# Attention block, Vector engine schedule: layer-norm statistics computed one step earlier and the last V evacuation moved into the next step

A Trainium2 kernel in raw Bass, reviewed for correctness before it was run.

## The reference

~~~python
import numpy as np
import jax
import jax.numpy as jnp
def _softmax(x, axis=-1):
    return jax.nn.softmax(x, axis=axis)
def _gelu(x):
    return jax.nn.gelu(x, approximate=True)
def _silu(x):
    return jax.nn.silu(x)
def _sigmoid(x):
    return jax.nn.sigmoid(x)
def _layernorm(x, axis=-1, eps=1e-05):
    m = jnp.mean(x, axis=axis, keepdims=True)
    v = jnp.var(x, axis=axis, keepdims=True)
    return (x - m) / jnp.sqrt(v + eps)
def _scatter_add(tgt, idx, src, axis=0):
    return tgt.at[idx].add(src)
def _segment_sum(src, seg, n):
    return jax.ops.segment_sum(src, seg, n)
kernel_name = 'mk_seq_preln_d1_jaxref_r4_31269d'
def setup_inputs(seed: int=0):
    np.random.seed(seed)
    _w = jnp.asarray
    def _L0_attn_setup():
        import jax, jax.numpy as jnp
        import numpy as np
        HIDDEN = 1024
        NUM_HEADS = 32
        HEAD_DIM = HIDDEN // NUM_HEADS
        def _fp8_roundtrip(x):
            return x.astype(jnp.float8_e4m3fn).astype(jnp.float32)
        key = jax.random.key(seed)
        ks = jax.random.split(key, 10)
        B, S = (2, 1024)
        hidden_states = jax.random.normal(ks[0], (B, S, HIDDEN), dtype=jnp.float32)
        scale = 0.02
        def lin(kw, kb):
            w = jax.random.normal(kw, (HIDDEN, HIDDEN), dtype=jnp.float32) * scale
            b = jax.random.normal(kb, (HIDDEN,), dtype=jnp.float32) * scale
            return (w, b)
        wq, bq = lin(ks[1], ks[2])
        wk, bk = lin(ks[3], ks[4])
        wv, bv = lin(ks[5], ks[6])
        wl, bl = lin(ks[7], ks[8])
        wq, bq = (_fp8_roundtrip(wq), _fp8_roundtrip(bq))
        wk, bk = (_fp8_roundtrip(wk), _fp8_roundtrip(bk))
        wv, bv = (_fp8_roundtrip(wv), _fp8_roundtrip(bv))
        return {'hidden_states': hidden_states, 'wq': wq, 'bq': bq, 'wk': wk, 'bk': bk, 'wv': wv, 'bv': bv, 'wl': wl, 'bl': bl}
    _L0_attn_in = _L0_attn_setup()
    def _L0_ffn_setup():
        import jax, jax.numpy as jnp
        import numpy as np
        NF4_CODE = jnp.array([-1.0, -0.6961928009986877, -0.5250730514526367, -0.39491748809814453, -0.28444138169288635, -0.18477343022823334, -0.09105003625154495, 0.0, 0.07958029955625534, 0.16093020141124725, 0.24611230194568634, 0.33791524171829224, 0.44070982933044434, 0.5626170039176941, 0.7229568362236023, 1.0], dtype=jnp.float32)
        BLOCKSIZE = 64
        def nf4_quant_dequant(w):
            shape = w.shape
            flat = w.reshape(-1, BLOCKSIZE)
            absmax = jnp.max(jnp.abs(flat), axis=1, keepdims=True)
            normalized = flat / jnp.where(absmax == 0, 1.0, absmax)
            bounds = (NF4_CODE[:-1] + NF4_CODE[1:]) * 0.5
            idx = jnp.searchsorted(bounds, normalized)
            return (NF4_CODE[idx] * absmax).reshape(shape)
        key = jax.random.key(seed)
        k1, k2, k3, kx = jax.random.split(key, 4)
        D, H = (1024, 2752)
        scale = 0.02
        w1 = jax.random.normal(k1, (H, D), jnp.float32) * scale
        w2 = jax.random.normal(k2, (H, D), jnp.float32) * scale
        w3 = jax.random.normal(k3, (D, H), jnp.float32) * scale
        x = jax.random.normal(kx, (2, 512, D), jnp.float32)
        return {'x': x, 'w1': w1, 'w2': w2, 'w3': w3}
    _L0_ffn_in = _L0_ffn_setup()
    _d = {'L0_attn_hidden_states': _L0_attn_in['hidden_states'], 'L0_attn_wq': _L0_attn_in['wq'], 'L0_attn_bq': _L0_attn_in['bq'], 'L0_attn_wk': _L0_attn_in['wk'], 'L0_attn_bk': _L0_attn_in['bk'], 'L0_attn_wv': _L0_attn_in['wv'], 'L0_attn_bv': _L0_attn_in['bv'], 'L0_attn_wl': _L0_attn_in['wl'], 'L0_attn_bl': _L0_attn_in['bl'], 'L0_ffn_w1': _L0_ffn_in['w1'], 'L0_ffn_w2': _L0_ffn_in['w2'], 'L0_ffn_w3': _L0_ffn_in['w3']}
    _x0 = _d['L0_attn_hidden_states']
    _d['L0_attn_hidden_states'] = jax.random.normal(jax.random.fold_in(jax.random.key(seed), 1), (1, 2048, 1024), dtype=_x0.dtype)
    del _x0
    return _d
def reference(L0_attn_hidden_states, L0_attn_wq, L0_attn_bq, L0_attn_wk, L0_attn_bk, L0_attn_wv, L0_attn_bv, L0_attn_wl, L0_attn_bl, L0_ffn_w1, L0_ffn_w2, L0_ffn_w3):
    def _L0_attn_ref(hidden_states, wq, bq, wk, bk, wv, bv, wl, bl):
        import jax, jax.numpy as jnp
        import numpy as np
        HIDDEN = 1024
        NUM_HEADS = 32
        HEAD_DIM = HIDDEN // NUM_HEADS
        def _fp8_roundtrip(x):
            return x.astype(jnp.float8_e4m3fn).astype(jnp.float32)
        B, S, E = hidden_states.shape
        H, D = (NUM_HEADS, HEAD_DIM)
        q = (hidden_states @ wq.T + bq).reshape(B, S, H, D)
        k = (hidden_states @ wk.T + bk).reshape(B, S, H, D)
        v = (hidden_states @ wv.T + bv).reshape(B, S, H, D)
        latent = hidden_states @ wl.T + bl
        scores = jnp.einsum('bshd,bstd->bsht', q, k) / np.sqrt(D).astype(np.float32)
        probs = jax.nn.softmax(scores, axis=-1)
        context = jnp.einsum('bsht,bstd->bshd', probs, v).reshape(B, S, E)
        return context
    def _L0_ffn_ref(x, w1, w2, w3):
        import jax, jax.numpy as jnp
        import numpy as np
        NF4_CODE = jnp.array([-1.0, -0.6961928009986877, -0.5250730514526367, -0.39491748809814453, -0.28444138169288635, -0.18477343022823334, -0.09105003625154495, 0.0, 0.07958029955625534, 0.16093020141124725, 0.24611230194568634, 0.33791524171829224, 0.44070982933044434, 0.5626170039176941, 0.7229568362236023, 1.0], dtype=jnp.float32)
        BLOCKSIZE = 64
        def nf4_quant_dequant(w):
            shape = w.shape
            flat = w.reshape(-1, BLOCKSIZE)
            absmax = jnp.max(jnp.abs(flat), axis=1, keepdims=True)
            normalized = flat / jnp.where(absmax == 0, 1.0, absmax)
            bounds = (NF4_CODE[:-1] + NF4_CODE[1:]) * 0.5
            idx = jnp.searchsorted(bounds, normalized)
            return (NF4_CODE[idx] * absmax).reshape(shape)
        dq1 = nf4_quant_dequant(w1)
        dq2 = nf4_quant_dequant(w2)
        dq3 = nf4_quant_dequant(w3)
        gate = jnp.einsum('bsd,hd->bsh', x, dq1)
        up = jnp.einsum('bsd,hd->bsh', x, dq2)
        h = jax.nn.silu(gate) * up
        return jnp.einsum('bsh,dh->bsd', h, dq3)
    x = L0_attn_hidden_states
    x = x + _L0_attn_ref(_layernorm(x, axis=-1), L0_attn_wq, L0_attn_bq, L0_attn_wk, L0_attn_bk, L0_attn_wv, L0_attn_bv, L0_attn_wl, L0_attn_bl)
    x = x + _L0_ffn_ref(_layernorm(x, axis=-1), L0_ffn_w1, L0_ffn_w2, L0_ffn_w3)
    return x
_drawn_inputs = setup_inputs
def setup_inputs(seed=0):
    import zlib
    import numpy as np
    out = dict(_drawn_inputs(seed))
    spreads = {}
    factors = {'L0_attn_bq': 32.693, 'L0_attn_bk': 22.291, 'L0_attn_bv': 8.0}
    for name, (base, spread) in spreads.items():
        noise = np.random.default_rng([zlib.crc32(name.encode()), seed]).standard_normal(out[name].shape)
        drawn = base * np.exp(spread * noise) if base else spread * noise
        out[name] = jnp.asarray(drawn.astype(out[name].dtype))
    for name, factor in factors.items():
        out[name] = (out[name] * factor).astype(out[name].dtype)
    return out
~~~

## The kernel before

This version passed the check below.

Parts that the change does not touch are left out, as marked.

~~~python
from contextlib import ExitStack
import numpy as np
import concourse.bass as bass
from concourse import mybir
F32 = mybir.dt.float32
F16 = mybir.dt.float16
I32 = mybir.dt.int32
I8 = mybir.dt.int8
ALU = mybir.AluOpType
ACT = mybir.ActivationFunctionType
AX = mybir.AxisListType
ALL_MAX = bass.bass_isa.ReduceOp.max
P = 128
QUAD = 32
BANK = 512
EPS = 1e-5
X_SCALE = 2.0 ** 10
TINY = 2.0 ** -60
EXPONENT_BITS = 0x7F800000
BLOCK = 64
NF4 = np.array([-1.0, -0.6961928009986877, -0.5250730514526367, -0.39491748809814453,
                -0.28444138169288635, -0.18477343022823334, -0.09105003625154495, 0.0,
# ... lines 23 to 25 left out
LEVELS = len(NF4) - 1
BOUNDS = (NF4[:-1] + NF4[1:]) * np.float32(0.5)
def strict_compare(bound):
# ... lines 29 to 31 left out
    for k in range(2000):
        scale = np.float32(1.0 + k * 2.0 ** -23)
        bias = np.float32(np.float64(scale) * middle)
        off = abs(np.float64(bias) / np.float64(scale) - middle)
        if best is None or off < best[0]:
            best = (off, float(scale), -float(bias))
    return best[1], best[2]
COMPARE = [strict_compare(b) for b in BOUNDS]
GRID = 2.0 ** 25
HALF_STEP = [float(np.round((np.float64(NF4[i + 1]) - np.float64(NF4[i])) / 2 * GRID) / GRID)
             for i in range(LEVELS)]
SIGN_RING = 5
# ... lines 44 to 53 left out
def layer(nc, x, wq, bq, wk, bk, wv, bv, w1, w2, w3, out):
    TOK, E = x.shape[-2:]
    FF = w1.shape[0]
    HD = QUAD
    HEADS = E // HD
    C = E // P
    T = TOK // P
    SB = TOK // BANK
    FT = FF // P
    REST = FF - FT * P
    NB = E // BLOCK
    HALVES = E // BANK
    GROUP = 2
    UNITS = 3 * (FT + 1)
    x_dram = x.rearrange("a s e -> (a s) e")
    x1_dram = nc.dram_tensor("x1", [TOK, E], F32).ap()
    x2_hi_dram = nc.dram_tensor("x2_hi_dram", [TOK, E], F16).ap()
    x2_lo_dram = nc.dram_tensor("x2_lo_dram", [TOK, E], F16).ap()
    with ExitStack() as whole:
        def sem(name):
            return whole.enter_context(nc.semaphore(name))
        def keep(name, shape, dt=F32):
            return whole.enter_context(nc.sbuf_tensor(name, shape, dt))
        bank = whole.enter_context(nc.psum_tensor("bank", [P, 8, BANK], F32))
# ... lines 78 to 98 left out
def attention(nc, g):
    C, T, E, NB, FT, REST, HEADS, HD, HALVES = (g[k] for k in "C T E NB FT REST HEADS HD HALVES".split())
# ... lines 101 to 110 left out
    with ExitStack() as mine:
        def sb(name, shape, dt=F32):
            return mine.enter_context(nc.sbuf_tensor(name, shape, dt))
# ... lines 114 to 122 left out
        RING = 4
        FILLS = C * 2
        with nc.sbuf_tensor("w_raw", [P, 3, C, E], F32) as w_raw, nc.Block() as block:
# ... lines 126 to 194 left out
        x_nat = sb("x_nat", [P, 2, E])
        x_res = sb("x_res", [P, E])
        xT_hi = sb("xT_hi", [P, 2, C, P], F16)
        xT_lo = sb("xT_lo", [P, 2, C, P], F16)
        x2_hi = sb("x2_hi", [P, C, P], F16)
        x2_lo = sb("x2_lo", [P, C, P], F16)
        qkv = sb("qkv", [P, 3, E])
        qT = sb("qT", [P, QUAD, HEADS])
        kT = sb("kT", [P, QUAD, HEADS])
        vT = sb("vT", [P, QUAD, HD])
        q_diag = sb("q_diag", [P, QUAD, P])
        p_diag = sb("p_diag", [P, QUAD, P])
        probs = sb("probs", [P, QUAD, HEADS])
        flipped = sb("flipped", [P, E])
        ff_raw = sb("ff_raw", [P, E])
        stats2 = sb("stats2", [P, 2, 6])
        mean_var2 = sb("mean_var2", [P, 2])
        var_eps2 = sb("var_eps2", [P, 1])
        rstd2 = sb("rstd2", [P, 1])
        bias_in = sem("bias_in")
        diag_zero = sem("diag_zero")
        x_in = [sem("x_in0"), sem("x_in1")]
        res_in = sem("res_in")
        var_ready = sem("var_ready")
        rstd_ready = sem("rstd_ready")
        normed = sem("normed")
        x_turned = sem("x_turned")
        x_hi_done = sem("x_hi_done")
        x_lo_done = sem("x_lo_done")
        projected = sem("projected")
        evacuated = sem("evacuated")
        q_ready = sem("q_ready")
        q_placed = sem("q_placed")
        k_ready = sem("k_ready")
        v_ready = sem("v_ready")
        scores_done = sem("scores_done")
        centered = sem("centered")
        exp_done = sem("exp_done")
        p_ready = sem("p_ready")
        p_placed = sem("p_placed")
        context_done = sem("context_done")
        ctx_ready = sem("ctx_ready")
        res_done = sem("res_done")
        x1_out = sem("x1_out")
        var2_ready = sem("var2_ready")
        rstd2_ready = sem("rstd2_ready")
        normed2 = sem("normed2")
        x2_turned = sem("x2_turned")
        x2_hi_done = sem("x2_hi_done")
        x2_lo_done = sem("x2_lo_done")
        x2_out = sem("x2_out")
        ff_in = sem("ff_in")
        held = sem("held")
        absmax_done = sem("absmax_done")
        PROJ_RING = 4
        mixing = bank[:, 4:6].rearrange("p b n -> p (b n)")
        scores = mixing.rearrange("p (t h) -> p t h", h=HEADS)
        context = mixing.rearrange("p (t d) -> p t d", d=HD)
        TURN = 6
        quadrants = [slice(a * QUAD, (a + 1) * QUAD) for a in range(P // QUAD)]
        LOOP = (T - 4) // 2
        MARKS = 8
        def all_steps(eng, step):
            step(0, 0, None, attend=False, end=False)
            step(1, 1, None, end=False)
            with eng.Fori(0, LOOP) as it:
                for u in range(2):
                    step(it * 2 + 2 + u, u, it)
            step(T - 2, 0, None)
            step(T - 1, 1, None, normalize=False)
            step(T, 0, None, project=False, normalize=False)
            step(T + 1, 1, None, project=False, normalize=False, attend=False)
        IN_LOOP = (5, 4)
        assert FT == 2 + 3 * LOOP + 1 and REST
        def looks(n, u, it):
            if it is not None:
                places = [u * IN_LOOP[0] + k for k in range(IN_LOOP[u])]
                return [(it * 3 + 2 + q // 3, q % 3, it * 9 + 6 + q, P) for q in places]
            tile = {0: 0, 1: 1, T - 2: FT - 1, T - 1: FT}.get(n)
            return [] if tile is None else [(tile, m, tile * 3 + m, P if tile < FT else REST) for m in range(3)]
        with nc.Block() as block:
            @block.sync
            def _(sp):
                def load_x(n, slot):
                    sp.dma_start(x_nat[:, slot], x_dram[bass.ds(n * P, P), :]).then_inc(x_in[slot], 16)
                def load_res(n):
                    sp.dma_start(x_res[:], x_dram[bass.ds(n * P, P), :]).then_inc(res_in, 16)
                def load_ff(tile, m, j, rows):
                    first = tile * P
                    sp.wait_ge(absmax_done, j + 1)
                    if m == 2:
                        sp.sem_inc(held, 1)
                    if m < 2:
                        sp.dma_start(ff_raw[0:rows], (w1, w2)[m][bass.ds(first, rows), :]).then_inc(ff_in, 16)
                    else:
                        sp.dma_start(ff_raw[:, 0:C * rows].rearrange("p (t h) -> p t h", t=C),
                                     w3.rearrange("(t p) h -> p t h", p=P)[:, :, bass.ds(first, rows)]).then_inc(ff_in, 16)
                def step(n, u, it, project=True, normalize=True, attend=True, end=True):
                    todo = looks(n, u, it)
                    if normalize and not (it is None and n + 2 >= T):
                        sp.wait_ge(x_turned, 2 * n + 2)
                        load_x(n + 2, u)
                    for look in todo[:1]:
                        load_ff(*look)
                    if end:
                        sp.wait_ge(res_done, n - 1)
                        sp.dma_start(x1_dram[bass.ds((n - 2) * P, P), :], x_res[:]).then_inc(x1_out, 16)
                    for look in todo[1:4]:
                        load_ff(*look)
                    if end and attend:
                        sp.wait_ge(x2_turned, 2 * (n - 1))
                        load_res(n - 1)
                    for look in todo[4:]:
                        load_ff(*look)
                    if end:
                        sp.wait_ge(x2_lo_done, 2 * n)
                        sp.sem_inc(held, 1)
                        for dram, part in ((x2_hi_dram, x2_hi), (x2_lo_dram, x2_lo)):
                            sp.dma_start(dram[bass.ds((n - 2) * P, P), :], part[:].rearrange("p c s -> p (c s)")).then_inc(x2_out, 16)
                sp.sem_inc(x2_out, 32)
                load_x(0, 0)
                load_x(1, 1)
                for m in range(3):
                    sp.dma_start(bias[:, m], b_qkv[m].rearrange("(o n) -> o n", o=1).to_broadcast([P, E])).then_inc(bias_in, 16)
                load_res(0)
                all_steps(sp, step)
                sp.wait_ge(x1_out, 16 * T)
                sp.wait_ge(x2_out, 32 * (T + 1))
            @block.gpsimd
            def _(pool):
                def step(n, u, it, project=True, normalize=True, attend=True, end=True):
                    if normalize:
                        inv_std(n + 1)
                    if end:
                        pool.wait_ge(ctx_ready, n - 1)
                        pool.wait_ge(res_in, 16 * (n - 1))
                        nc.gpsimd.tensor_tensor(x_res[:], x_res[:], flipped[:], ALU.add).then_inc(res_done, 1)
                        pool.wait_ge(var2_ready, n - 1)
                        nc.gpsimd.tensor_tensor(rstd2[:], var_eps2[:], power[:, 0:1], ALU.pow).then_inc(rstd2_ready, 1)
                def inv_std(n):
                    pool.wait_ge(var_ready, n + 1)
                    nc.gpsimd.tensor_tensor(rstd[:], var_eps[:], power[:, 0:1], ALU.pow).then_inc(rstd_ready, 1)
                inv_std(0)
                pool.memset(q_diag[:], 0.0).then_inc(diag_zero, 1)
                pool.memset(p_diag[:], 0.0).then_inc(diag_zero, 1)
                all_steps(pool, step)
            @block.vector
            def _(dve):
                def moments(rows, part, mv, ve, ready):
                    for h in range(2):
                        last = nc.vector.bn_stats(part[:, h], rows[:, h * BANK:(h + 1) * BANK])
                    seq.mark(last)
                    seq.wait(dve)
                    dve.sem_inc(held, 1)
                    seq.mark(nc.vector.bn_aggr(mv[:], part[:].rearrange("p h s -> p (h s)")))
                    seq.wait(dve)
                    nc.vector.tensor_scalar(ve[:], mv[:, 1:2], EPS, None, ALU.add).then_inc(ready, 1)
                def split_lo(n, lo, hi, hi_done, lo_done):
                    for h in range(2):
                        dve.wait_ge(hi_done, 2 * n + h + 1)
                        nc.vector.scalar_tensor_tensor(lo[:, 4 * h:4 * h + 4].rearrange("p c s -> p (c s)"), bank[:, TURN + h], X_SCALE,
                                                       hi[:, 4 * h:4 * h + 4].rearrange("p c s -> p (c s)"),
                                                       ALU.mult, ALU.subtract).then_inc(lo_done, 1)
                def norm_stats(n, slot, loaded):
                    dve.wait_ge(x_in[slot], 16 * loaded)
                    moments(x_nat[:, slot], stats, mean_var, var_eps, var_ready)
                def norm_apply(n, slot):
                    dve.wait_ge(rstd_ready, n + 1)
                    nc.vector.tensor_scalar(x_nat[:, slot], x_nat[:, slot], mean_var[:, 0:1], rstd[:, 0:1],
                                            ALU.subtract, ALU.mult).then_inc(normed, 1)
                def evacuate(n, u, m, h):
                    i = 2 * m + h
                    cols = slice(h * BANK, (h + 1) * BANK)
                    dve.wait_ge(projected, 6 * n + i + 1)
                    nc.vector.scalar_tensor_tensor(qkv[:, m, cols], bank[:, (6 * u + i) % PROJ_RING], un_scale[:, m:m + 1],
                                                   bias[:, m, cols], ALU.mult, ALU.add).then_inc(evacuated, 1)
                def look_at(tile, m, j, rows):
                    dve.wait_ge(ff_in, 16 * (j + 1))
                    if m < 2:
                        part, blocks = slice(0, rows), NB
                    else:
                        part, blocks = slice(0, P), C * rows // BLOCK
                    if rows == P:
                        to = absmax[:].rearrange("p t m b -> p (t m b)")[:, bass.ds(j * NB, NB)]
                    else:
                        to = absmax[part, tile, m, 0:NB] if m < 2 else absmax[:, tile, m, 0::P // rows]
                    nc.vector.tensor_reduce(to, ff_raw[part, 0:blocks * BLOCK].rearrange("p (b e) -> p b e", e=BLOCK),
                                            AX.X, ALU.max, apply_absolute_value=True).then_inc(absmax_done, 1)
                def step(n, u, it, project=True, normalize=True, attend=True, end=True):
                    todo = looks(n, u, it)
                    def look():
                        if todo:
                            look_at(*todo.pop(0))
                    if it is not None:
                        seq.at(before_loop + it * (2 * MARKS) + u * MARKS)
                    if normalize:
                        norm_stats(n + 1, 1 - u, (n + 1) // 2 + 1 if it is None else it + 2 + u)
                    if end:
                        dve.wait_ge(context_done, n - 1)
                        seq.wait(dve)
                        seq.mark(nc.vector.tensor_tensor(probs[:], context, inv_sum[:].unsqueeze(2).to_broadcast([P, QUAD, HD]),
                                                         ALU.mult))
                        seq.wait(dve)
                        nc.vector.transpose(flipped[:].rearrange("p (h d) -> p d h", d=HD),
                                            probs[:].rearrange("p t d -> p d t")).then_inc(ctx_ready, 1)
                    if attend:
                        dve.wait_ge(evacuated, 6 * n)
                        nc.vector.transpose(vT[:].rearrange("p t d -> p d t"),
                                            qkv[:, 2].rearrange("p (h d) -> p d h", d=HD)).then_inc(v_ready, 1)
                    if normalize:
                        norm_apply(n + 1, 1 - u)
                    look()
                    if end:
                        dve.wait_ge(res_done, n - 1)
                        moments(x_res[:], stats2, mean_var2, var_eps2, var2_ready)
                    if project:
                        evacuate(n, u, 0, 0)
                    look()
                    if project:
                        evacuate(n, u, 0, 1)
                        dve.wait_ge(evacuated, 6 * n + 2)
                        if not (it is None and n == 0):
                            dve.wait_ge(q_placed, n)
                        nc.vector.transpose(qT[:].rearrange("p t h -> p h t"),
                                            qkv[:, 0].rearrange("p (h d) -> p h d", d=HD)).then_inc(q_ready, 1)
                    if end:
                        dve.wait_ge(rstd2_ready, n - 1)
                        dve.wait_ge(x1_out, 16 * (n - 1))
                        nc.vector.tensor_scalar(x_res[:], x_res[:], mean_var2[:, 0:1], rstd2[:, 0:1],
                                                ALU.subtract, ALU.mult).then_inc(normed2, 1)
                    if attend:
                        dve.wait_ge(scores_done, n)
                        seq.mark(nc.vector.tensor_reduce(row_max[:], scores, AX.X, ALU.max))
                        seq.wait(dve)
                        nc.vector.tensor_tensor(probs[:], scores, row_max[:].unsqueeze(2).to_broadcast([P, QUAD, HEADS]),
                                                ALU.subtract).then_inc(centered, 1)
                    look()
                    if normalize:
                        split_lo(n + 1, xT_lo[:, 1 - u], xT_hi[:, 1 - u], x_hi_done, x_lo_done)
                    if attend:
                        dve.wait_ge(exp_done, n)
                        seq.mark(nc.vector.tensor_reduce(row_sum[:], probs[:], AX.X, ALU.add))
                        seq.wait(dve)
                        seq.mark(nc.vector.reciprocal(inv_sum[:], row_sum[:]))
                        if end:
                            dve.wait_ge(res_done, n - 1)
                        nc.vector.transpose(flipped[:].rearrange("p (t h) -> p t h", h=HEADS), probs[:]).then_inc(p_ready, 1)
                    if project:
                        evacuate(n, u, 1, 0)
                    look()
                    if project:
                        evacuate(n, u, 1, 1)
                        dve.wait_ge(evacuated, 6 * n + 4)
                        nc.vector.transpose(kT[:].rearrange("p t h -> p h t"),
                                            qkv[:, 1].rearrange("p (h d) -> p h d", d=HD)).then_inc(k_ready, 1)
                    if end:
                        split_lo(n - 2, x2_lo, x2_hi, x2_hi_done, x2_lo_done)
                    look()
                    if project:
                        evacuate(n, u, 2, 0)
                        evacuate(n, u, 2, 1)
                    if it is not None:
                        assert seq.off == MARKS
                        if u == 1:
                            seq.at(before_loop + LOOP * 2 * MARKS)
                before_loop = 3 * 4 + 2 + 2 + 5
                dve.sem_inc(absmax_done, 1)
                dve.sem_inc(x2_lo_done, 2)
                dve.wait_ge(consts_set, 5 + LEVELS)
                seq.at(3 * 4)
                norm_stats(0, 0, 1)
                norm_apply(0, 0)
                split_lo(0, xT_lo[:, 0], xT_hi[:, 0], x_hi_done, x_lo_done)
                dve.wait_ge(bias_in, 48)
                all_steps(dve, step)
                dve.wait_ge(absmax_done, 3 * FT + 3 + 1)
            @block.scalar
            def _(act):
                def split_hi(n, hi, turned, hi_done):
                    for h in range(2):
                        act.wait_ge(turned, 2 * n + h + 1)
                        nc.scalar.activation(hi[:, 4 * h:4 * h + 4].rearrange("p c s -> p (c s)"), bank[:, TURN + h],
                                             ACT.Copy, scale=X_SCALE).then_inc(hi_done, 1)
                def place(diag, compact, done):
                    for rows in quadrants:
                        last = nc.scalar.activation(diag[rows, :, rows], compact[rows].rearrange("p (t h) -> p t h", h=HEADS), ACT.Copy)
                    last.then_inc(done, 1)
                def step(n, u, it, project=True, normalize=True, attend=True, end=True):
                    if attend:
                        act.wait_ge(centered, n)
                        flat = probs[:].rearrange("p t h -> p (t h)")
                        nc.scalar.activation(flat, flat, ACT.Exp, scale=float(1 / np.sqrt(np.float32(HD)))).then_inc(exp_done, 1)
                    if normalize:
                        split_hi(n + 1, xT_hi[:, 1 - u], x_turned, x_hi_done)
                    if attend:
                        act.wait_ge(p_ready, n)
                        if end:
                            act.wait_ge(context_done, n - 1)
                        place(p_diag, flipped[:], p_placed)
                    if end:
                        act.wait_ge(x2_out, 32 * (n - 1))
                        split_hi(n - 2, x2_hi, x2_turned, x2_hi_done)
                    if project:
                        act.wait_ge(q_ready, n + 1)
                        if attend:
                            act.wait_ge(scores_done, n)
                        place(q_diag, qT[:].rearrange("p t h -> p (t h)"), q_placed)
                split_hi(0, xT_hi[:, 0], x_turned, x_hi_done)
                act.wait_ge(diag_zero, 2)
                all_steps(act, step)
            @block.tensor
            def _(pe):
                def turn(rows, done):
                    for h in range(2):
                        for c in range(4 * h, 4 * h + 4):
                            last = nc.tensor.transpose(bank[:, TURN + h, (c % 4) * P:(c % 4 + 1) * P], rows[:, c * P:(c + 1) * P], ident[:])
                        last.then_inc(done, 1)
                def project_one(n, u, it, m, between=None):
                    for h in range(2):
                        i = 2 * m + h
                        to = bank[:, (6 * u + i) % PROJ_RING]
                        cols = slice(h * BANK, (h + 1) * BANK)
                        if not (it is None and n == 0 and i < PROJ_RING):
                            pe.wait_ge(evacuated, 6 * n + i + 1 - PROJ_RING)
                        passes = [(x, w) for c in range(C) for x, w in ((xT_hi[:, u, c], wT_hi[:, c, m, cols]),
                                                                        (xT_hi[:, u, c], wT_lo[:, c, m, cols]),
                                                                        (xT_lo[:, u, c], wT_hi[:, c, m, cols]))]
                        for j, (x, w) in enumerate(passes):
                            ins = nc.tensor.matmul(to, x, w, start=j == 0, stop=j == len(passes) - 1)
                            if j == len(passes) - 1:
                                ins.then_inc(projected, 1)
                            t = h * len(passes) + j - (2 * len(passes) - QUAD)
                            if between and t >= 0:
                                between(t, t + 1)
                def step(n, u, it, project=True, normalize=True, attend=True, end=True):
                    def score(first, last):
                        if first == 0:
                            pe.wait_ge(q_placed, n)
                            pe.wait_ge(k_ready, n)
                            if end:
                                pe.wait_ge(ctx_ready, n - 1)
                        for t in range(first, last):
                            ins = nc.tensor.matmul(scores[:, t], q_diag[:, t], kT[:, t], start=True, stop=True)
                        if last == QUAD:
                            ins.then_inc(scores_done, 1)
                    def mix(first, last):
                        if first == 0:
                            pe.wait_ge(p_placed, n)
                            pe.wait_ge(v_ready, n)
                        for t in range(first, last):
                            ins = nc.tensor.matmul(context[:, t], p_diag[:, t], vT[:, t], start=True, stop=True)
                        if last == QUAD:
                            ins.then_inc(context_done, 1)
                    if project:
                        pe.wait_ge(x_lo_done, 2 * n + 2)
                        project_one(n, u, it, 0, score if attend else None)
                    elif attend:
                        score(0, QUAD)
                    if normalize:
                        pe.wait_ge(normed, n + 2)
                        if end:
                            pe.wait_ge(x2_lo_done, 2 * (n - 1))
                        turn(x_nat[:, 1 - u], x_turned)
                    if project:
                        project_one(n, u, it, 1)
                    if end:
                        pe.wait_ge(normed2, n - 1)
                        if normalize:
                            pe.wait_ge(x_lo_done, 2 * (n + 2))
                        else:
                            pe.wait_ge(x2_lo_done, 2 * (n - 1))
                        turn(x_res[:], x2_turned)
                    if project:
                        project_one(n, u, it, 2, mix if attend else None)
                    elif attend:
                        mix(0, QUAD)
                pe.wait_ge(normed, 1)
                turn(x_nat[:, 0], x_turned)
                all_steps(pe, step)
def feed_forward(nc, g):
    C, T, E, NB, FT, REST, SB, HALVES, GROUP, UNITS = (g[k] for k in "C T E NB FT REST SB HALVES GROUP UNITS".split())
    bank, ident, sem = g["bank"], g["ident"], g["sem"]
    absmax, compare_bias, power = (g[k] for k in "absmax compare_bias power".split())
    top, top_all, pow2, inv_pow2, w_scale, un_scale = (g[k] for k in "top top_all pow2 inv_pow2 w_scale un_scale".split())
    x1_dram, x2_hi_dram, x2_lo_dram, out = (g[k] for k in "x1_dram x2_hi_dram x2_lo_dram out".split())
    w1, w2, w3 = g["w1"], g["w2"], g["w3"]
    out_dram = out.rearrange("a s e -> (a s) e")
    GATE, UP, TURN, DOWN = 0, 2, 4, 6
    ROUNDS = (FT + 1) // GROUP
    ST_BLOCK = BANK // P
    UNIT = ((0, 0), (1, 0), (0, 1), (1, 1), (2, 0), (2, 1), (0, 2), (1, 2), (0, 3))
    AHEAD = 3
    WINDOWS = 6
    with ExitStack() as mine:
        def sb(name, shape, dt=F32):
            return mine.enter_context(nc.sbuf_tensor(name, shape, dt))
        acc = sb("acc", [P, T, E])
        x2T_hi = sb("x2T_hi", [P, T, C, P], F16)
        x2T_lo = sb("x2T_lo", [P, T, C, P], F16)
        inv_absmax = sb("inv_absmax", [P, FT + 1, 3, NB])
        w12T_hi = sb("w12T_hi", [P, 2, 2, C, P], F16)
        w12T_lo = sb("w12T_lo", [P, 2, 2, C, P], F16)
        w3T_hi = sb("w3T_hi", [P, 2, E], F16)
        w3T_lo = sb("w3T_lo", [P, 2, E], F16)
        hT_hi = sb("hT_hi", [P, 2, SB * BANK], F16)
        hT_lo = sb("hT_lo", [P, 2, SB * BANK], F16)
        w_nat = sb("w_nat", [P, 2, E])
        codes = sb("codes", [P, 2, E])
        signs = sb("signs", [P, SIGN_RING, E], I8)
        hidden = sb("hidden", [P, 2, BANK])
        down_part = sb("down_part", [P, 2, BANK])
        spare = codes[:, 1]
        squares = spare[:, 0:(FT + 1) * 2 * NB].rearrange("p (t m b) -> p t m b", m=2, b=NB)
        norms = spare[:, (FT + 1) * 2 * NB:][:, 0:(FT + 1) * 2].rearrange("p (t m) -> p t m", m=2)
        norm_prod = spare[:, (FT + 1) * 2 * (NB + 1):][:, 0:FT + 1]
        seq = Count(sem("scale_seq"))
        inv_ready = sem("inv_ready")
        ff_max = sem("ff_max")
        ff_max_all = sem("ff_max_all")
        ff_floor = sem("ff_floor")
        ff_root = sem("ff_root")
        scaled = sem("scaled")
        x2_in = [sem(f"x2_in{b}") for b in range(SB)]
        acc_in = sem("acc_in")
        w_in = [sem("ffw_in0"), sem("ffw_in1")]
        divided = sem("divided")
        held = sem("held3")
        sign_set = sem("sign_set")
        left_sum = sem("left_sum")
        sign_used = sem("sign_used")
        rounded = sem("rounded")
        w_turned = sem("ffw_turned")
        w_hi_done = sem("ffw_hi_done")
        w_lo_done = sem("ffw_lo_done")
        gate_done = sem("gate_done")
        up_done = sem("up_done")
        silu_done = sem("silu_done")
        hidden_done = [sem("hidden_done0"), sem("hidden_done1")]
        h_hi_done = sem("h_hi_done")
        h_lo_done = [sem("h_lo_done0"), sem("h_lo_done1")]
        down_read = [sem("down_read0"), sem("down_read1")]
        down_done = [sem("down_done0"), sem("down_done1")]
        summed = sem("summed")
        stored = sem("stored")
        def down_bank(st, h):
            return bank[:, DOWN + h] if st % 2 == 0 else bank[:, (GATE, UP)[h]]
        def rows_of(m, size):
            return (size, E) if m < 2 else (P, C * size)
        def per_block(table, r, v, size):
            m, ahead = UNIT[v]
            rows, cols = rows_of(m, size)
            if size == P:
                part = table[:].rearrange("p t m b -> p (t m b)")[:, bass.ds((r * 2 + ahead) * (3 * NB) + m * NB, NB)]
            else:
                part = table[0:rows, r * 2 + ahead, m, 0:NB] if m < 2 else table[:, r * 2 + ahead, m, 0::P // size]
            return part.unsqueeze(2).to_broadcast([rows, cols // BLOCK, BLOCK])
        def rounds(eng, body):
            with eng.Fori(0, ROUNDS - 2) as r:
                body(r, (P, P, P, P))
            body(ROUNDS - 2, (P, P, P, REST))
            body(ROUNDS - 1, (P, REST, 0, 0))
        def size_of(v, sizes):
            return sizes[UNIT[v][1]] if v < len(UNIT) else 0
        def ring(v, k):
            return (LEVELS * v + k) % SIGN_RING
        def split_parts(w12T, w3T, m, par, h, size):
            if m < 2:
                return (w12T[:, par, m, 4 * h:4 * h + 4, 0:size],
                        bank[:, TURN + h].rearrange("p (c s) -> p c s", s=P)[:, :, 0:size])
# ... lines 664 to 666 left out
        def _(sp):
            def load(r, v, size):
# ... lines 669 to 676 left out
                if m < 2:
                    sp.dma_start(w_nat[0:rows, slot], (w1, w2)[m][bass.ds(first, rows), :]).then_inc(w_in[slot], 16)
                else:
                    sp.dma_start(w_nat[:, slot, 0:cols].rearrange("p (t h) -> p t h", t=C),
                                 w3.rearrange("(t p) h -> p t h", p=P)[:, :, bass.ds(first, size)]).then_inc(w_in[slot], 16)
# ... lines 682 to 700 left out
        def _(pool):
# ... lines 702 to 723 left out
            def body(r, sizes):
                for w in range(WINDOWS):
# ... lines 726 to 730 left out
                    if w < 4:
                        hidden_lo(r, w // 2, w % 2 * 2, sizes[w // 2])
                        hidden_lo(r, w // 2, w % 2 * 2 + 1, sizes[w // 2])
                    else:
                        for i in range(T // 2):
                            add_down(r, (w - 4) * (T // 2) + i)
# ... lines 737 to 814 left out
        def _(dve):
            V = nc.vector
            def sum_steps(r, v, size, ks):
# ... lines 818 to 820 left out
                for k in ks:
# ... lines 822 to 825 left out
                    for h, (done, credit) in enumerate(((left_sum, 0), (sign_used, SIGN_RING))):
                        half = slice(h * cols // 2, (h + 1) * cols // 2)
                        if k == 0:
                            V.tensor_scalar(total[:, half], part[:, half], HALF_STEP[0], None, ALU.mult).then_inc(done, 1)
                        else:
                            dve.wait_ge(done, unit * LEVELS + credit + k)
                            V.scalar_tensor_tensor(total[:, half], part[:, half], HALF_STEP[k], total[:, half],
# ... lines 833 to 912 left out
        def _(pe):
            def turn(r, v, size):
# ... lines 915 to 918 left out
                for h in range(HALVES):
                    for c in range(4 * h, 4 * h + 4):
                        if m < 2:
                            last = nc.tensor.transpose(bank[:, TURN + h, c % 4 * P:c % 4 * P + size],
                                                       codes[0:size, slot, c * P:(c + 1) * P], ident[0:size, 0:size])
                        else:
                            last = nc.tensor.transpose(bank[0:size, TURN + h, c % 4 * P:(c % 4 + 1) * P],
                                                       codes[:, slot, c * size:(c + 1) * size], ident[:])
# ... lines 927 to 981 left out
_INS = ["L0_attn_hidden_states", "L0_attn_wq", "L0_attn_bq", "L0_attn_wk", "L0_attn_bk", "L0_attn_wv", "L0_attn_bv",
        "L0_ffn_w1", "L0_ffn_w2", "L0_ffn_w3"]
def kernel(**inputs):
# ... lines 985 to 988 left out
    for name in _INS:
        a = np.ascontiguousarray(inputs[name])
        arrays[f"in_{name}"] = a
        args.append(nc.dram_tensor(f"in_{name}", a.shape, mybir.dt.from_np(a.dtype), kind="ExternalInput").ap())
    shape = arrays["in_L0_attn_hidden_states"].shape
    out = nc.dram_tensor("out", shape, F32, kind="ExternalOutput").ap()
# ... lines 995 to 998 left out
~~~

## The change

The change reorders the Vector engine's work in the attention pipeline. The statistics of token tile n+2 are now taken at the end of step n, so GPSIMD can compute the inverse standard deviation before step n+1 needs it. The evacuation of the second half of V moves to the next step, just ahead of the transpose that reads it, so the Vector engine does not end a step waiting for the last projection. The prelude takes the statistics of tile 1, and the loop's starting mark count is restated for the new order.

~~~diff
--- before.py
+++ after.py
@@ -386,10 +386,8 @@
                         if todo:
                             look_at(*todo.pop(0))
                     if it is not None:
                         seq.at(before_loop + it * (2 * MARKS) + u * MARKS)
-                    if normalize:
-                        norm_stats(n + 1, 1 - u, (n + 1) // 2 + 1 if it is None else it + 2 + u)
                     if end:
                         dve.wait_ge(context_done, n - 1)
                         seq.wait(dve)
                         seq.mark(nc.vector.tensor_tensor(probs[:], context, inv_sum[:].unsqueeze(2).to_broadcast([P, QUAD, HD]),
@@ -397,8 +395,9 @@
                         seq.wait(dve)
                         nc.vector.transpose(flipped[:].rearrange("p (h d) -> p d h", d=HD),
                                             probs[:].rearrange("p t d -> p d t")).then_inc(ctx_ready, 1)
                     if attend:
+                        evacuate(n - 1, 1 - u, 2, 1)
                         dve.wait_ge(evacuated, 6 * n)
                         nc.vector.transpose(vT[:].rearrange("p t d -> p d t"),
                                             qkv[:, 2].rearrange("p (h d) -> p d h", d=HD)).then_inc(v_ready, 1)
                     if normalize:
@@ -451,21 +450,23 @@
                         split_lo(n - 2, x2_lo, x2_hi, x2_hi_done, x2_lo_done)
                     look()
                     if project:
                         evacuate(n, u, 2, 0)
-                        evacuate(n, u, 2, 1)
+                    if it is not None or n + 2 < T:
+                        norm_stats(n + 2, u, n // 2 + 2 if it is None else it + 3)
                     if it is not None:
                         assert seq.off == MARKS
                         if u == 1:
                             seq.at(before_loop + LOOP * 2 * MARKS)
-                before_loop = 3 * 4 + 2 + 2 + 5
+                before_loop = 3 * 4 + 2 * 2 + 2 + 7
                 dve.sem_inc(absmax_done, 1)
                 dve.sem_inc(x2_lo_done, 2)
                 dve.wait_ge(consts_set, 5 + LEVELS)
                 seq.at(3 * 4)
                 norm_stats(0, 0, 1)
                 norm_apply(0, 0)
                 split_lo(0, xT_lo[:, 0], xT_hi[:, 0], x_hi_done, x_lo_done)
+                norm_stats(1, 1, 1)
                 dve.wait_ge(bias_in, 48)
                 all_steps(dve, step)
                 dve.wait_ge(absmax_done, 3 * FT + 3 + 1)
             @block.scalar
~~~

## The check

The check is the build for the chip, then a run in the instruction-level simulator with its race detector on. The run must end, and the outputs must be finite and agree with the reference within bounds. The ways it can end:

A. it passes
B. a data race: two accesses to the same memory (SBUF, PSUM or DRAM) that nothing orders, a PSUM bank conflict among them
C. a semaphore race: a wait that different increments can meet, or an increment or clear that is not ordered with a wait and can change what the wait sees
D. deadlock or hang: instructions wait on each other for ever, whether the build finds the cycle, the simulator stops, or the run times out
E. NaN or inf turns up in an output or on the way
F. wrong values: finite, but they differ from the reference by more than the check allows
G. a read of memory that was never written or still holds another tile's data, or an access out of bounds
H. the build refuses the kernel: no space, an operand or instruction that the hardware rules do not allow, or a check of the builder such as low-precision accumulation
I. the chip stops the program with an error

## The review, before the run

Sizes: T = 16, LOOP = 6, FT = 21, MARKS = 8. Steps 0 and 1 run straight, n = 2..13 in the loop, and 14..17 straight.

**Which tiles get statistics.** The prelude does tiles 0 and 1. Step n does tile n+2 under `if it is not None or n + 2 < T`, which gives tiles 2 to 15 once each. `norm_apply(n + 1, 1 - u)` still covers tiles 1 to 15.

**Load counts.** Tile n+2 sits in slot u and is load number n//2+2 of that slot. In the loop n//2 = it+1, so `it + 3` is right. The sync engine issues the load at the start of step n after `x_turned >= 2n+2`. The tensor engine reaches that value in step n-1 (in its prelude for n = 0), so the new wait closes no cycle.

**`mean_var`, `var_eps`, `rstd`.** `norm_apply(n+1)` waits for `rstd_ready` at n+2, so GPSIMD has finished reading `var_eps`. `norm_stats(n+2)` overwrites it later in the same Vector stream. GPSIMD rewrites `rstd` only after the next `var_ready`, which follows that apply. Safe.

**Moved evacuation.** `evacuate(n - 1, 1 - u, 2, 1)` runs in steps 1 to 16, once per projected tile. It waits for `projected >= 6n` and uses bank (6(1-u)+5)%4, the same bank as before the move. `evacuated` then reaches 6n, so `dve.wait_ge(evacuated, 6 * n)` still orders the write of `qkv[:, 2]` before the `vT` transpose.

**Projection ring.** The tensor engine needs `evacuated` at 6n-3 and 6n-2 for Q in step n. It needs 6n only for the second half of K. Scores need `ctx_ready`, which the Vector engine raises before the moved evacuation. No cycle here.

**Looks, `q_diag`, `p_diag`, second norm.** Their order and counts are unchanged.

**Mark counter `seq`: the place that deserves the least trust.** Inside the loop, waits are computed from a hand-written base: `seq.at(before_loop + it * (2 * MARKS) + u * MARKS)`. The base must equal the increments really made before the loop. The body of `Count` is not shown; its use implies one increment per `mark` and a wait on base plus offset.

Marks per piece:
- `moments` makes 2: the last `bn_stats` and `bn_aggr`.
- `attend` makes 3: `row_max`, `row_sum`, `inv_sum`.
- `end` makes 3: `probs` and the second `moments`.

The total is 8, which agrees with `assert seq.off == MARKS`.

Old order: 12 from setup, 2 for tile 0, 2 in step 0, and 2+3 = 5 in step 1. That is 21, and the old line `3 * 4 + 2 + 2 + 5` is 21.

New order:
- Setup: 12.
- Prelude, tiles 0 and 1: 4, running total 16.
- Step 0, tile 2: 2, running total 18.
- Step 1, `attend` 3 plus tile 3's statistics 2: 5, running total 23.

The new line is `before_loop = 3 * 4 + 2 * 2 + 2 + 7`, which is 25. Step 1 is counted as 7, though `end=False` leaves it at 5. The moved evacuation raises `evacuated`, not `seq`, so nothing supplies the other 2.

On the first loop trip (n = 2, u = 0) the Vector engine sets its base to 25. It passes `dve.wait_ge(context_done, n - 1)` and reaches `seq.wait(dve)`, which asks for 25 while the semaphore holds 23. Every later `seq.mark` is in the Vector engine's own stream, behind this wait, so the value cannot rise.

`ctx_ready` and `v_ready` then stop, the tensor engine stalls in the scores, and GPSIMD and sync stall too. The loop assertion cannot catch this, because it checks marks per step and not the base.

Steps 0 and 1 use the straight base of 12 with a running offset, so their waits are right and nothing goes wrong earlier. A base too low would have let waits pass early and raced; this one is too high, so it stops.

Chances: A 3%, B 1%, C 1%, D 93%, E 0%, F 1%, G 0%, H 1%, I 0%.

Forecast: D

## The result

The version deadlocked.

~~~text
DeadlockException: Deadlock detected!
simulate(): machine quiescent with 42 timeline(s) still parked — deadlock:
  core 0 I-1001: parked on SemWait { wait: SyncWait { sync_type: semaphore, id: 101, ant_name: Some("dve_seq"), wait_mode: sem_ge_reg, wait_value: None, wait_reg: Some("DVE_tmp_998") }, receive_overhead_ns: 7 }
  core 0 I-1003: parked on DeviceAcquire { device: Engine { engine: DVE, component: WAIT_STAGE }, role: OTHER, parts: DeviceParts { mask: 65535, mode: 0 } }
  core 0 I-1535: parked on SemWait { wait: SyncWait { sync_type: semaphore, id: 129, ant_name: Some("centered"), wait_mode: sem_ge_reg, wait_value: None, wait_reg: Some("Activation_tmp_1532") }, receive_overhead_ns: 8 }
  core 0 I-2112: parked on DeviceAcquire { device: Engine { engine: PE, component: WAIT_STAGE }, role: OTHER, parts: DeviceParts { mask: 65535, mode: 0 } }
  core 0 I-2112: parked on SemWait { wait: SyncWait { sync_type: semaphore, id: 134, ant_name: Some("ctx_ready"), wait_mode: sem_ge_reg, wait_value: None, wait_reg: Some("PE_tmp_2109") }, receive_overhead_ns: 29 }
  core 0 I-2113: parked on DeviceAcquire { device: Engine { engine: PE, component: WAIT_STAGE }, role: OTHER, parts: DeviceParts { mask: 65535, mode: 0 } }
  core 0 I-2114: parked on DeviceAcquire { device: Engine { engine: PE, component: WAIT_STAGE }, role: OTHER, parts: DeviceParts { mask: 65535, mode: 0 } }
  core 0 I-2115: parked on DeviceAcquire { device: Engine { engine: PE, component: WAIT_STAGE }, role: OTHER, parts: DeviceParts { mask: 65535, mode: 0 } }
  core 0 I-2116: parked on DeviceAcquire { device: Engine { engine: PE, component: WAIT_STAGE }, role: OTHER, parts: DeviceParts { mask: 65535, mode: 0 } }
  core 0 I-2117: parked on DeviceAcquire { device: Engine { engine: PE, component: WAIT_STAGE }, role: OTHER, parts: DeviceParts { mask: 65535, mode: 0 } }
  core 0 I-2118: parked on DeviceAcquire { device: Engine { engine: PE, component: WAIT_STAGE }, role: OTHER, parts: DeviceParts { mask: 65535, mode: 0 } }
  core 0 I-2119: parked on DeviceAcquire { device: Engine { engine: PE, component: WAIT_STAGE }, role: OTHER, parts: DeviceParts { mask: 65535, mode: 0 } }
  core 0 I-2123: parked on DeviceAcquire { device: Engine { engine: PE, component: ISSUE_QUEUE }, role: OTHER, parts: DeviceParts { mask: 65535, mode: 0 } }
  core 0 I-834: parked on SemWait { wait: SyncWait { syn
~~~

## The repair

A later version passed the same check. Against the failing version:

~~~diff
--- before.py
+++ after.py
@@ -451,19 +451,19 @@
                     look()
                     if project:
                         evacuate(n, u, 2, 0)
                     if it is not None or n + 2 < T:
                         norm_stats(n + 2, u, n // 2 + 2 if it is None else it + 3)
                     if it is not None:
                         assert seq.off == MARKS
                         if u == 1:
                             seq.at(before_loop + LOOP * 2 * MARKS)
-                before_loop = 3 * 4 + 2 * 2 + 2 + 7
+                before_loop = 3 * 4 + 2 * 2 + 2 + 5
                 dve.sem_inc(absmax_done, 1)
                 dve.sem_inc(x2_lo_done, 2)
                 dve.wait_ge(consts_set, 5 + LEVELS)
                 seq.at(3 * 4)
                 norm_stats(0, 0, 1)
                 norm_apply(0, 0)
                 split_lo(0, xT_lo[:, 0], xT_hi[:, 0], x_hi_done, x_lo_done)
                 norm_stats(1, 1, 1)
                 dve.wait_ge(bias_in, 48)
~~~

## Why

**The fault.** One line causes it:

`before_loop = 3 * 4 + 2 * 2 + 2 + 7`

The right-hand side is 25. It is the base that loop waits on `seq` are computed from, through `seq.at(before_loop + it * (2 * MARKS) + u * MARKS)`. The base has to equal the increments that the Vector engine has really made when it enters the loop. The body of `Count` is not printed. Its use implies that `mark` adds one and that `wait` asks for base plus offset.

**The real count before the loop.**
- Setup, by `seq.at(3 * 4)`: 12.
- `norm_stats(0, 0, 1)` and `norm_stats(1, 1, 1)`, two marks each in `moments`: 4, total 16.
- Step 0, statistics of tile 2: 2, total 18.
- Step 1, `row_max`, `row_sum` and `inv_sum`: 3, then statistics of tile 3: 2, total 23.

Step 1 is called with `end=False`, so it has neither the marked `probs` product nor the second `moments`. The moved `evacuate(n - 1, 1 - u, 2, 1)` raises `evacuated`, not `seq`. The base is therefore 2 too high.

**The order of events.** Steps 0 and 1 run from base 12 with a running offset, so their waits are right. The first loop step is n = 2, u = 0, it = 0. The Vector engine passes `dve.wait_ge(context_done, n - 1)`, because step 1 mixed its context. The next line is `seq.wait(dve)`, which asks for 25 while the semaphore holds 23. Every further mark comes after this wait in the same stream, so nothing can raise the value.

The rest stalls behind that point:
- `ctx_ready` is raised after the wait and has not been raised at all yet. In step 2 the tensor engine stops in `score` at `pe.wait_ge(ctx_ready, n - 1)`.
- `centered` is also raised later in the Vector step. It stands at 1, and the scalar engine's step 2 opens with `act.wait_ge(centered, n)`, which asks for 2.

The message shows these waits: `dve_seq` from a Vector register, `centered` from an Activation register and `ctx_ready` from a PE register. A wait value held in a register fits code inside the loop.

**The repair.** It changes only that line, to `3 * 4 + 2 * 2 + 2 + 5`, which is 23. The first wait then asks for what the semaphore holds. Each trip adds 16, and `seq.at(before_loop + LOOP * 2 * MARKS)` gives 23 + 96 = 119, the true total after the loop. This cures the fault; no wait was removed.

The moved evacuation, the earlier statistics and their load counts stand unchanged in the version that passed. They did not cause the deadlock; the earlier statistics only changed the count that the base has to state.

**Not settled.** The printed part of the message gives neither the value asked for nor the value held, and it is cut off. The 25, the 23 and the first trip come from counting the code.

## On a chip

The same hang should be expected on a chip, not run: the wait asks for a count that only later instructions of the same engine's stream can supply. The Trainium skill, "Debugging Trainium Hangs", lists unsatisfiable semaphore waits as a cause of kernel hangs, and such a run would end in the execution timeout.

## The review in hindsight

The review forecast D and named the line. The deciding step was to count the marks before the loop instead of trusting the constant: setup 12, two prelude tiles 4, step 0 2, step 1 5, total 23 against 25. Recounting the old order first, and finding that it gave exactly the old 21, supported the way marks are counted although `Count` is not printed.

It also noted why `assert seq.off == MARKS` is silent: that line checks marks per step, not the base. It placed the stall at the first `seq.wait(dve)` of the first trip, and the message's `dve_seq` and `ctx_ready` waits agree.

One small gap: its list of stalled engines leaves out the scalar engine, which the message shows parked on `centered`. This does not affect the forecast. The places it called safe, among them the moved evacuation, the projection ring and the load counts, are unchanged in the version that passed.

## What to carry to other kernels

When work moves across a loop boundary, recount every hand-written semaphore base from the code that really runs before the loop, with each step's flags applied; here `end=False` made step 1 worth 5 marks. Recount the old order too: if that reproduces the old constant, it supports the counting rule. An assertion on increments per step says nothing about the base. A base that is too high, on a counter that only the waiting engine raises, stops that engine at its first wait for the base plus every increment made since.
